# A change to a kernel

A Trainium2 kernel in raw Bass. Each change is traced through the code before it is run; then its result is given, and at the end why.

## The inputs

The reference program's inputs, by name, type and shape:

~~~text
x: float32 [4, 512, 512]
ctx_2048: float32 [4, 1024, 512]
L0_xattn_Wq: float32 [512, 512]
L0_xattn_Wg: float32 [512, 512]
L0_xattn_bg: float32 [512]
L0_xattn_Wkv: float32 [1024, 512]
L0_xattn_Wo: float32 [512, 512]
L0_ffn_Wr: float32 [512, 8]
L0_ffn_We: float32 [8, 512, 512]
L0_ffn_be: float32 [8, 512]
~~~

## The kernel

This version passes the check below. Parts that the changes do not touch are left out, as marked.

~~~python
from contextlib import ExitStack
import concourse.bass as bass
from concourse import mybir
F32 = mybir.dt.float32
F32R = mybir.dt.float32r
BF16 = mybir.dt.bfloat16
U32 = mybir.dt.uint32
I32 = mybir.dt.int32
ALU = mybir.AluOpType
ACT = mybir.ActivationFunctionType
AX_X = mybir.AxisListType.X
P = 128
HEADS = 16
ATTN_EPS = 1e-6
NORM_EPS = 1e-5
def xattn_moe_kernel(nc, x, ctx_in, wq_t, wg_t, bg, wkv_t, wo_t, wr, we, be, out):
    B, L, D = x.shape
    S = ctx_in.shape[1]
    E = we.shape[0]
    KT = D // P
    ST = S // P
    TT = L // P
    G = D // P
    HG = HEADS // G
    HD = D // HEADS
    CW = P + HG
    assert L == D == 512 and ST == 8 and TT == KT == 4 and E == 8
    GROUP_TILES = ((B - 1) * TT, TT)
    ROWS = [n * P + P for n in GROUP_TILES]
    TILES = [2 * n + E - 1 for n in GROUP_TILES]
    FIRST = [0, TILES[0]]
    M_ALL = sum(TILES)
    NQ = B * TT
    xs_dram = [nc.dram_tensor(f"xs{g}", [E * ROWS[g], D], F32, kind="Internal").ap() for g in range(2)]
    y_dram = [nc.dram_tensor(f"y{g}", [TILES[g] * P, D], F32, kind="Internal").ap() for g in range(2)]
    x2_dram = nc.dram_tensor("x2_rows", [B * L, D], F32, kind="Internal").ap()
    out_rows = out.rearrange("b l d -> (b l) d")
    with ExitStack() as stack:
        def sb(name, shape, dt=F32):
            return stack.enter_context(nc.sbuf_tensor(name, shape, dt))
        def sem(name):
            return stack.enter_context(nc.semaphore(name))
        R = sb("R", [P, 2 * E, KT, D], F32R)
        WK, WV, WQ, WG, WO = range(5)
        def w_hi(n):
            return R[:, 2 + 2 * n, :, :]
        def w_lo(n):
            return R[:, 3 + 2 * n, :, :]
        xT_hi, xT_lo = R[:, 12, :, :], R[:, 13, :, :]
        ctxT_hi = R[:, 14, 0:2, :].rearrange("p s (k c) -> p s k c", k=KT)
        ctxT_lo = R[:, 14, 2:4, :].rearrange("p s (k c) -> p s k c", k=KT)
        agT_hi = R[:, 15, 0:2, :].rearrange("p s (k c) -> p s k c", k=KT)
        agT_lo = R[:, 15, 2:4, :].rearrange("p s (k c) -> p s k c", k=KT)
        aux = sb("aux", [P, 4, D], F32R)
        xsT_hi = aux[:, 0:2, :].rearrange("p s (k c) -> p s k c", k=KT)
        xsT_lo = aux[:, 2:4, :].rearrange("p s (k c) -> p s k c", k=KT)
        wraw = sb("wraw", [P, 2, KT, D])
        w_raw = [wraw[:, 0, :, :], wraw[:, 1, :, :]]
        x_raw = wraw[:, 1, :, :]
        e_raw = wraw[:, 0, :, :]
        BUF = 4 * D + G * 2 * CW + 2 * D
        buf = sb("buf", [P, BUF])
        ctx_raw = buf[:, 0:4 * D].rearrange("p (s t d) -> p s t d", s=2, t=2)
        vones = buf[:, 4 * D:4 * D + 2 * G * CW].rearrange("p (s g c) -> p s g c", s=2, g=G)
# ... lines 65 to 84 left out
        before = sb("before", [P, P], BF16)
# ... lines 86 to 129 left out
        tp = [stack.enter_context(nc.psum_tensor(f"tp{i}", [P, KT, P], F32)) for i in range(2)]
        pj = [stack.enter_context(nc.psum_tensor(f"pj{i}", [P, D], F32)) for i in range(4)]
        kvb = [stack.enter_context(nc.psum_tensor(f"kvb{i}", [P, D], F32)) for i in range(2)]
# ... lines 133 to 139 left out
        scattered = [sem(f"scattered{i}") for i in range(TT)]
        padded = [sem(f"padded{g}") for g in range(2)]
        xs_loaded = [sem(f"xs_loaded{i}") for i in range(2)]
        y_stored = [sem(f"y_stored{i}") for i in range(2)]
        gathered = [sem(f"gathered{i}") for i in range(4)]
        x2r_loaded = [sem(f"x2r_loaded{i}") for i in range(2)]
        x2r_late = [sem(f"x2r_late{i}") for i in range(4)]
        out_stored = [sem(f"out_stored{i}") for i in range(4)]
        e_loaded = [sem(f"e_loaded{i}") for i in range(2)]
        consts, zeroed = sem("consts"), sem("zeroed")
        w_high, w_low = sem("w_high"), sem("w_low")
        e_high, we_ready = sem("e_high"), sem("we_ready")
        planned = sem("planned")
        half_combined = sem("half_combined")
        gidx_done, combined = sem("gidx_done"), sem("combined")
        dve_step, pool_step = sem("dve_step"), sem("pool_step")
        dve_passed, pool_passed = sem("dve_passed"), sem("pool_passed")
        PER = {
            "t_c": ST, "h_c": ST, "l_c": ST, "t_x": TT, "h_x": TT, "l_x": TT, "t_a": TT, "h_a": TT, "l_a": TT,
            "t_z": TT, "h_z": TT, "k": ST, "v": ST, "kv": ST, "q": G, "g": TT, "at": TT, "wo": TT,
            "logit": TT, "prefix": TT, "expk": ST, "khat": ST, "v_copied": ST, "kvbd": 1,
            "expq": G, "qhat": G, "biased": TT, "gate": TT, "mean_x": 1, "scale_x": 1, "xn": TT, "ag": TT,
            "x2": TT, "mean_x2": TT, "scale_x2": TT, "x2n": TT, "logit_copied": TT, "gap": TT, "egap": TT, "picked": TT,
            "ranked": TT, "slot": TT,
        }
        SEMS = {name: sem(name) for name in PER}
        def nth(name, b, i):
            return (b + 1) * PER[name] + i + 1
        MOE = {name: sem(name) for name in ("t_m", "h_m", "l_m", "m_done", "y_copied")}
        def mth(m):
            return m + 3
        KEYS = []
        turn_before = {1: ("z", 0), 2: ("z", 1), 3: ("z", 2), 4: ("z", 3), 6: ("x", 0), 7: ("x", 1)}
        logits = {1: 0, 2: 1, 3: 2, 4: 3}
        prefixes = {2: 0, 3: 1, 4: 2, 5: 3}
        for i in range(ST):
            KEYS += [("T", *turn_before[i])] if i in turn_before else []
            KEYS += [("P", "k", i), ("T", "c", i + 1) if i + 1 < ST else ("T", "x", 2), ("P", "v", i)]
            KEYS += [("L", "", logits[i])] if i in logits else []
# ... lines 179 to 182 left out
        QUERIES = [("Q", "", g) for g in range(G)]
# ... lines 184 to 186 left out
        TP_USES, PJ_USES = [], []
        for step, kind, i in KEYS + QUERIES:
# ... lines 189 to 194 left out
        TP_USES = TP_USES[-1:] + TP_USES[:-1]
        assert TP_USES[0] == ("l_c", 0, 0) and len(TP_USES) % 2 == 0 and len(PJ_USES) % 4 == 0
        def place(uses, name, i, second=0):
            return [use[:2] for use in uses].index((name, i)) + second
        def tp_bank(name, i):
            return tp[place(TP_USES, name, i) % 2]
        def halves(kind, i):
            if kind == "x":
                return xT_hi[:, :, i * P:(i + 1) * P], xT_lo[:, :, i * P:(i + 1) * P]
            hi, lo = (ctxT_hi, ctxT_lo) if kind == "c" else (agT_hi, agT_lo)
            return hi[:, i % 2, :, :], lo[:, i % 2, :, :]
        def pj_bank(name, i, second=0):
            return pj[place(PJ_USES, name, i, second) % 4]
        CHUNKS = {}
        for step, kind, i in KEYS:
# ... lines 210 to 212 left out
        def chunk_loaded(u):
            return w_loaded[u if u < 2 * KT else 2 * KT + u // KT - 2]
        def tiles(m):
            return [("T", "m", m + 1), ("M", "", m)]
        START = tiles(0) + [("T", "z", 0), ("T", "z", 1)] + tiles(1) + [("L", "", 0), ("T", "z", 2)] + tiles(2)
# ... lines 218 to 221 left out
        N_COMB = GROUP_TILES[0]
        LOOP2 = M_ALL - N_COMB
        assert (FIRST[1] - LOOP1) % 2 == 0 and N_COMB == 12 and LOOP2 % 2 == 0 and LOOP2 > FIRST[1]
        def res_tile(c):
            return x2r[:, bass.ds(c, 1), :].rearrange("p a d -> p (a d)")
        block = stack.enter_context(nc.Block())
        @block.sync
        def _(sp):
            srcs = [wkv_t[:, 0:D], wkv_t[:, D:2 * D], wq_t, wg_t, wo_t]
            def load_w_chunks(n):
                for k in range(KT):
                    sp.dma_start(w_raw[n][:, k, :], srcs[n][k * P:(k + 1) * P, :]).then_inc(chunk_loaded(KT * n + k), 16)
            def load_w(n):
                sp.dma_start(w_raw[n], srcs[n].rearrange("(k p) d -> p k d", p=P)).then_inc(chunk_loaded(KT * n), 16)
            def ctx_pair(b, j):
                sp.wait_ge(SEMS["t_c"], nth("t_c", b, 2 * j - 3))
                sp.dma_start(ctx_raw[:, j % 2, :, :],
                             ctx_in[b, 2 * j * P:(2 * j + 2) * P, :].rearrange("(t p) d -> p t d", p=P)).then_inc(ctx_loaded[j % 2], 16)
            def store_x2(b):
                sp.wait_ge(SEMS["x2"], nth("x2", b, TT - 1))
                sp.dma_start(x2_dram[bass.ds(b * L, L), :].rearrange("(t p) d -> p t d", p=P), x2[:, :, :]).then_inc(x2_stored, 16)
            def load_x(b):
                sp.dma_start(x_raw, x[b, :, :].rearrange("(t p) d -> p t d", p=P)).then_inc(x_loaded, 16)
# ... lines 245 to 259 left out
            with sp.Fori(0, B - 1) as b:
# ... lines 261 to 265 left out
                ctx_pair(b + 1, 3)
            def load_tile(g, m, slot):
                row = sp.value_load(tile_row[0:1, bass.ds(m, 1)], min_val=0, max_val=E * ROWS[g] - P)
                sp.wait_ge(MOE["t_m"], mth(m - 2))
                sp.dma_start(xs_raw[:, slot, :], xs_dram[g][bass.ds(row, P), :]).then_inc(xs_loaded[slot], 16)
            def pad(g, e, src):
                row = sp.value_load(pad_row[0:1, g, bass.ds(e, 1)], min_val=0, max_val=E * ROWS[g] - P)
                sp.dma_start(xs_dram[g][bass.ds(row, P), :], src).then_inc(padded[g], 16)
            def load_x2r(c, n, loaded):
                sp.dma_start(x2r[:, c % 8:c % 8 + n, :], x2_dram[c * P:(c + n) * P, :].rearrange("(t p) d -> p t d", p=P)).then_inc(loaded, 16)
            PAIRS = (FIRST[1] - 3) // 2
            sp.wait_ge(planned, 1)
            sp.wait_ge(zeroed, 1)
            with sp.Fori(0, E) as e:
                pad(0, e, zeros[:, :])
            sp.wait_ge(padded[0], 16 * E)
            for t in range(TT):
                sp.wait_ge(scattered[t], 32 * (B - 1))
            load_tile(0, 0, 0)
            load_tile(0, 1, 1)
            sp.wait_ge(SEMS["qhat"], nth("qhat", B - 1, G - 1))
            for e in range(E):
                sp.dma_start(be_all[:, e, :], be[e:e + 1, :].broadcast_to((P, D))).then_inc(be_loaded, 16)
            load_tile(0, 2, 0)
            sp.wait_ge(x2_stored, 16 * B)
            sp.wait_ge(SEMS["x2"], nth("x2", B - 1, TT - 1))
            load_x2r(4, 4, x2r_loaded[1])
            with sp.Fori(0, PAIRS - 4) as h:
                load_tile(0, 2 * h + 3, 1)
                load_tile(0, 2 * h + 4, 0)
            sp.wait_ge(planned, 2)
            sp.wait_ge(zeroed, 2)
            for m in range(FIRST[1] - E, FIRST[1]):
                load_tile(0, m, m % 2)
                e = m - (FIRST[1] - E)
                pad(1, e, bias[:, :])
                if e == 4:
                    sp.wait_ge(we_ready, 2 * E)
                if e >= 4:
                    load_x2r(e - 4, 1, x2r_loaded[0])
            sp.wait_ge(padded[1], 16 * E)
            for t in range(TT):
                sp.wait_ge(scattered[t], 32 * B)
            for m in range(FIRST[1], LOOP2):
                load_tile(1, m, m % 2)
            with sp.Fori(0, 3) as h:
                for s in range(2):
# ... lines 313 to 320 left out
        def _(pool):
# ... lines 322 to 328 left out
            def link(ins):
                n_step[0] += 1
                ins.then_inc(pool_step, 1)
                pool.wait_ge(pool_step, n_step[2] * n_step[1] + n_step[0])
            def passed():
                pool.sem_inc(pool_passed, 1)
            nc.gpsimd.memset(zeros[:, :], 0.0).then_inc(zeroed, 1)
            link(nc.gpsimd.memset(ident[:, :], 0.0))
            link(nc.gpsimd.affine_select(out=ident[:, :], in_=ident[:, :], compare_op=ALU.not_equal, fill=1.0,
                                         base=0, pattern=[[-1, P]], channel_multiplier=1))
            link(nc.gpsimd.memset(full[1], 1.0))
            nc.gpsimd.memset(vones[:, :, :, P:CW], 1.0).then_inc(consts, 1)
            nc.gpsimd.memset(mhalf[:, :], -0.5).then_inc(consts, 1)
            nc.gpsimd.memset(nt[:, 0:1], 0.0).then_inc(consts, 1)
            nc.gpsimd.memset(run[:, :, :], 0.0).then_inc(consts, 1)
            nc.gpsimd.iota(iota8[:, :], pattern=[[1, E]], base=0, channel_multiplier=0,
                           allow_small_or_imprecise_dtypes=True).then_inc(consts, 1)
# ... lines 346 to 360 left out
            link(nc.gpsimd.affine_select(out=below[:, :, :], in_=below[:, :, :], compare_op=ALU.is_ge, fill=1.0,
                                         base=0, pattern=[[-1, E], [1, E]], channel_multiplier=0))
            nc.gpsimd.tensor_copy(before[:, :], full[0]).then_inc(consts, 1)
            nc.gpsimd.tensor_copy(ones[:, :], full[1]).then_inc(consts, 1)
            def scatter(g, b, t):
                pool.wait_ge(SEMS["slot"], nth("slot", b, t))
                passed()
                for j in range(2):
                    nc.gpsimd.indirect_dma_start(out=xs_dram[g][:, :], out_offset=bass.IndirectOffsetOnAxis(ap=xidx[:, t, j:j + 1], axis=0),
                                                 in_=xn[t], in_offset=None).then_inc(scattered[t], 16)
            def scale(k, t0, n, name, b, i):
                pool.wait_ge(SEMS["mean" + name], nth("mean" + name, b, i))
                passed()
                link(nc.gpsimd.tensor_tensor(rstd[:, k, t0:t0 + n], rstd[:, k, t0:t0 + n], mhalf[:, 0:n], ALU.pow))
                nc.gpsimd.tensor_tensor(shift[:, k, t0:t0 + n], shift[:, k, t0:t0 + n], rstd[:, k, t0:t0 + n],
                                        ALU.mult).then_inc(SEMS["scale" + name], 1)
            def load_expert(e, h):
                pool.dma_start(e_raw[:, 2 * h:2 * h + 2, :],
                               we[e, h * 2 * P:(h + 1) * 2 * P, :].rearrange("(k p) f -> p k f", p=P)).then_inc(e_loaded[h], 16)
            def cut_expert(e, h):
                ks = slice(2 * h, 2 * h + 2)
                pool.wait_ge(e_loaded[h], 16 * (e + 1))
                nc.gpsimd.tensor_copy(R[:, 2 * e, ks, :], e_raw[:, ks, :]).then_inc(e_high, 1)
                pool.wait_ge(e_high, 2 * e + h + 1)
                nc.gpsimd.tensor_tensor(R[:, 2 * e + 1, ks, :], e_raw[:, ks, :], R[:, 2 * e, ks, :].bitcast(F32),
                                        ALU.subtract).then_inc(we_ready, 1)
                if e + 1 < E:
                    pool.wait_ge(we_ready, 2 * e + h + 1)
                    load_expert(e + 1, h)
            scale(0, 0, TT, "_x", 0, 0)
            pool.wait_ge(w_low, 5 * KT)
            load_expert(0, 0)
            load_expert(0, 1)
            cut_expert(0, 0)
            cut_expert(0, 1)
            start, per = n_step[0], TT + 1
            with pool.Fori(0, B - 1) as b:
                n_step[1:] = [per, b]
                for t in range(TT):
                    scale(1, t, 1, "_x2", b, t)
                scatter(0, b, 0)
                scatter(0, b, 1)
                scale(0, 0, TT, "_x", b + 1, 0)
                scatter(0, b, 2)
                scatter(0, b, 3)
                assert n_step[0] == start + per
            n_step[:] = [start + per * (B - 1), 0, 0]
            last = B - 1
            pool.wait_ge(SEMS["v"], nth("v", last, ST - 1))
            for h in range(4):
                cut_expert(1 + h // 2, h % 2)
            for t in range(TT):
                scale(1, t, 1, "_x2", last, t)
            pool.wait_ge(SEMS["wo"], nth("wo", last, TT - 1))
            nc.gpsimd.memset(bias[:, :], 0.0).then_inc(zeroed, 1)
            for e in range(3, E):
                for h in range(2):
                    cut_expert(e, h)
            for t in range(TT):
                scatter(1, last, t)
            def gather(g, c, slot):
                pool.wait_ge(gidx_done, c + 1)
                pool.wait_ge(combined, c + 1)
                passed()
                for j in range(2):
                    nc.gpsimd.indirect_dma_start(out=yg[slot][j], out_offset=None, in_=y_dram[g][:, :],
                                                 in_offset=bass.IndirectOffsetOnAxis(ap=gidx[:, slot, j:j + 1], axis=0)).then_inc(gathered[slot], 16)
            def y_ready(g):
                n = FIRST[g] + TILES[g]
                pool.wait_ge(y_stored[0], 16 + 16 * ((n + 1) // 2))
                pool.wait_ge(y_stored[1], 16 + 16 * (n // 2))
            for t in range(TT):
                pool.wait_ge(scattered[t], 32 * B)
            y_ready(0)
            with pool.Fori(0, N_COMB // 4) as h:
# ... lines 436 to 441 left out
        def _(act):
# ... lines 443 to 445 left out
            def high_w(u):
                act.wait_ge(chunk_loaded(u), 16)
                nc.scalar.copy(w_hi(u // KT)[:, u % KT, :], w_raw[u // KT][:, u % KT, :]).then_inc(w_high, 1)
            def high(kind, b, i, src=None):
                if kind == "c":
                    act.wait_ge(SEMS["v"], nth("v", b, i - 2))
                if kind == "a":
                    act.wait_ge(SEMS["wo"], nth("wo", b, i - 2))
                dst = x2T[:, i, :, :] if kind == "z" else halves(kind, i)[0]
                act.wait_ge(SEMS["t_" + kind], nth("t_" + kind, b, i))
                src = src if src is not None else tp_bank("h_z" if kind == "z" else "l_" + kind, i)[:, :, :]
                nc.scalar.copy(dst, src).then_inc(SEMS["h_" + kind], 1)
            LAST = B - 1
            def exp_gap(b, t):
                act.wait_ge(SEMS["gap"], nth("gap", b, t))
                nc.scalar.activation(egap[:, :], gap[:, :], ACT.Exp).then_inc(SEMS["egap"], 1)
            def norm(k, t, name, b, src):
                nc.scalar.activation(xn[t], src, ACT.Identity, bias=shift[:, k, t:t + 1], scale=rstd[:, k, t:t + 1]).then_inc(SEMS[name], 1)
            def norm_x(b, t, before_):
                act.wait_ge(SEMS["scale_x"], nth("scale_x", b, 0))
                if before_ is not None:
                    act.wait_ge(scattered[t], 32 * before_ + 32)
                    act.wait_ge(SEMS["t_z"], nth("t_z", before_, t))
                norm(0, t, "xn", b, x_raw[:, t, :])
            def norm_x2(b, t):
                act.wait_ge(SEMS["scale_x2"], nth("scale_x2", b, t))
                if t >= 2:
                    act.wait_ge(SEMS["t_a"], nth("t_a", b, t))
                norm(1, t, "x2n", b, x2[:, t, :])
            def keys(b, before_):
                for step, kind, i in KEYS:
                    if before_ is None and (step, i) in CHUNKS and kind in ("", "z"):
                        high_w(CHUNKS[step, i])
                    elif step == "T":
                        high(kind, b if kind != "z" else before_, i)
                    elif step == "P" and kind == "k":
                        act.wait_ge(SEMS["k"], nth("k", b, i))
                        act.wait_ge(SEMS["kv"], nth("kv", b, i - 2))
                        nc.scalar.activation(khat[:, i % 2, :], pj_bank("expk", i)[:, :], ACT.Relu)
                        act.wait_ge(SEMS["khat"], nth("khat", b, i - 2)) if i >= 2 else act.wait_ge(SEMS["qhat"], nth("qhat", b, i - 2))
                        nc.scalar.activation(expk[:, i % 2, :], pj_bank("expk", i)[:, :], ACT.Exp).then_inc(SEMS["expk"], 1)
                    elif step == "P":
                        act.wait_ge(SEMS["v"], nth("v", b, i))
                        act.wait_ge(SEMS["kv"], nth("kv", b, i - 2))
                        nc.scalar.copy(vones[:, i % 2, :, 0:P], pj_bank("v_copied", i)[:, :].rearrange("p (g c) -> p g c", g=G)).then_inc(SEMS["v_copied"], 1)
                        if i == 0 and before_ is not None:
                            norm_x2(before_, TT - 1)
                        if i in (4, 5):
                            norm_x(b, i - 4, before_)
                        if i == 6:
                            norm_x(b, 2, before_)
                            norm_x(b, 3, before_)
                    elif step == "L":
                        exp_gap(before_, i)
            def queries(b):
                for step, kind, i in QUERIES:
                    if step == "T" and kind == "c":
                        if b is LAST:
                            high_m(0, 0)
                        else:
                            high("c", b + 1, 0)
                    elif step == "T":
                        high(kind, b, i)
                    elif step == "Q":
                        act.wait_ge(SEMS["q"], nth("q", b, i))
                        nc.scalar.activation(qhat[:, i, :], pj_bank("expq", i)[:, :], ACT.Relu)
                        act.wait_ge(SEMS["qhat"], nth("qhat", b, i - 2)) if i >= 2 else act.wait_ge(SEMS["khat"], nth("khat", b, ST + i - 2))
                        nc.scalar.activation(expq[:, i % 2, :], pj_bank("expq", i)[:, :], ACT.Exp).then_inc(SEMS["expq"], 1)
                    elif step == "G":
                        act.wait_ge(SEMS["biased"], nth("biased", b, i))
                        nc.scalar.activation(gate[:, i, :], gate[:, i, :], ACT.Sigmoid).then_inc(SEMS["gate"], 1)
                    elif step == "O" and i >= 1:
                        norm_x2(b, i - 1)
            def high_m(m, slot):
                act.wait_ge(MOE["t_m"], mth(m))
                act.wait_ge(MOE["m_done"], mth(m - 2))
                nc.scalar.copy(xsT_hi[:, slot, :, :], tp[slot][:, :, :]).then_inc(MOE["h_m"], 1)
            act.wait_ge(zeroed, 1)
            nc.scalar.activation(egap[:, :], zeros[:, 0:1], ACT.Exp)
            high_w(0)
            high("c", 0, 0)
            for u in range(1, 2 * KT):
                high_w(u)
            keys(0, None)
            with act.Fori(0, B - 1) as b:
# ... lines 531 to 533 left out
            def store_y(g, m, slot):
                act.wait_ge(MOE["y_copied"], mth(m))
                act.dma_start(y_dram[g][bass.ds((m - FIRST[g]) * P, P), :], y_sb[slot]).then_inc(y_stored[slot], 16)
            def store_out(c, slot, res):
                act.wait_ge(combined, c + 5)
                act.dma_start(out_rows[bass.ds(c * P, P), :], res).then_inc(out_stored[slot], 16)
            for step, kind, i in START:
                if step == "T" and kind == "m":
# ... lines 542 to 574 left out
        def _(dve):
# ... lines 576 to 581 left out
            def link(ins):
                n_step[0] += 1
                ins.then_inc(dve_step, 1)
                dve.wait_ge(dve_step, n_step[2] * n_step[1] + n_step[0])
            def passed():
                dve.sem_inc(dve_passed, 1)
            def low_w(u):
                dve.wait_ge(w_high, u + 1)
                nc.vector.tensor_tensor(w_lo(u // KT)[:, u % KT, :], w_raw[u // KT][:, u % KT, :], w_hi(u // KT)[:, u % KT, :].bitcast(F32),
                                        ALU.subtract).then_inc(w_low, 1)
            LAST = B - 1
            def low(kind, b, i):
                hi, lo = halves(kind, i)
                dve.wait_ge(SEMS["h_" + kind], nth("h_" + kind, b, i))
                nc.vector.tensor_tensor(lo, tp_bank("l_" + kind, i)[:, :, :], hi.bitcast(F32), ALU.subtract).then_inc(SEMS["l_" + kind], 1)
            def low_m(m, slot):
                dve.wait_ge(MOE["h_m"], mth(m))
                nc.vector.tensor_tensor(xsT_lo[:, slot, :, :], tp[slot][:, :, :], xsT_hi[:, slot, :, :].bitcast(F32), ALU.subtract).then_inc(MOE["l_m"], 1)
            def stats_x(b, t):
                if t == 0:
                    dve.wait_ge(x_loaded, b * 16 + 16)
                link(nc.vector.bn_stats(stats[:, :], x_raw[:, t, :]))
                passed()
                agg = nc.vector.bn_aggr(mv[:, 0, t, :], stats[:, :])
                link(agg)
                if t == TT - 1:
                    centre(0, 0, TT, "mean_x")
            def centre(k, t0, n, name):
                nc.vector.tensor_scalar(shift[:, k, t0:t0 + n], mv[:, k, t0:t0 + n, 0], -1.0, None, ALU.mult)
                nc.vector.tensor_scalar(rstd[:, k, t0:t0 + n], mv[:, k, t0:t0 + n, 1], NORM_EPS, None, ALU.add).then_inc(SEMS[name], 1)
            def pick_two(b, t, bank):
# ... lines 613 to 617 left out
                link(nc.vector.max(top[:, :], lg[:, :]))
                nc.vector.tensor_tensor(gap[:, :], top[:, 1:2], top[:, 0:1], ALU.subtract).then_inc(SEMS["gap"], 1)
                link(nc.vector.max_index(idx8[:, :], top[:, :], lg[:, :]))
                link(nc.vector.tensor_copy(idf[:, t, :], idx8[:, :]))
# ... lines 622 to 642 left out
            def keys(b, before_):
                for step, kind, i in KEYS:
                    if before_ is None and (step, i) in CHUNKS and kind in ("", "z"):
                        low_w(CHUNKS[step, i])
                    elif step == "T" and kind != "z":
                        low(kind, b, i)
                    elif step == "P" and kind == "k":
                        dve.wait_ge(SEMS["expk"], nth("expk", b, i))
                        nc.vector.scalar_tensor_tensor(khat[:, i % 2, :], expk[:, i % 2, :], 1.0, khat[:, i % 2, :],
                                                       ALU.min, ALU.add).then_inc(SEMS["khat"], 1)
                    elif step == "P":
                        if i in (2, 3):
                            stats_x(b, 2 * i - 4)
                            stats_x(b, 2 * i - 3)
                    elif step == "L":
                        pick_two(before_, i, pj_bank("logit_copied", i))
                    elif step == "K":
                        rank_two(0, before_, i, pj_bank("ranked", i))
                dve.wait_ge(SEMS["kv"], nth("kv", b, ST - 1))
                for h in range(2):
                    m = mask[:, :].rearrange("p (a c) -> p a c", a=1).broadcast_to((P, 2, CW))
                    last = nc.vector.tensor_tensor(kvbd[:, 2 * h:2 * h + 2, :], kvp[h], m, ALU.mult)
                last.then_inc(SEMS["kvbd"], 1)
            def attend(b, t):
                banks = [pj_bank("ag", t, h) for h in range(2)]
# ... lines 668 to 673 left out
                link(nc.vector.reciprocal(z[:, t % 2, :], den[:, t % 2, :]))
                dve.wait_ge(SEMS["t_a"], nth("t_a", b, t - 2)) if t >= 2 else dve.wait_ge(SEMS["t_x"], nth("t_x", b, TT - 1))
                for h in range(2):
                    for g in range(2):
# ... lines 678 to 683 left out
                nc.vector.tensor_tensor(num[:, t % 2, :], num[:, t % 2, :], gate[:, t, :], ALU.mult).then_inc(SEMS["ag"], 1)
            def residual(b, t):
                dve.wait_ge(SEMS["wo"], nth("wo", b, t))
                nc.vector.tensor_tensor(x2[:, t, :], pj_bank("x2", t)[:, :], x_raw[:, t, :], ALU.add).then_inc(SEMS["x2"], 1)
                dve.wait_ge(SEMS["x2"], nth("x2", b, t))
                link(nc.vector.bn_stats(stats[:, :], x2[:, t, :]))
                passed()
                link(nc.vector.bn_aggr(mv[:, 1, t, :], stats[:, :]))
                centre(1, t, 1, "mean_x2")
            def queries(b):
                for step, kind, i in QUERIES:
                    if step == "T" and kind == "c":
                        if b is LAST:
                            low_m(0, 0)
                        else:
                            low("c", b + 1, 0)
                    elif step == "T":
                        low(kind, b, i)
                    elif step == "Q":
                        dve.wait_ge(SEMS["expq"], nth("expq", b, i))
                        nc.vector.scalar_tensor_tensor(qhat[:, i, :], expq[:, i % 2, :], 1.0, qhat[:, i, :],
                                                       ALU.min, ALU.add).then_inc(SEMS["qhat"], 1)
                    elif step == "G":
                        if i == 0:
                            dve.wait_ge(x2_stored, b * 16 + 16)
                            dve.wait_ge(SEMS["x2n"], nth("x2n", b, -1))
                        dve.wait_ge(SEMS["g"], nth("g", b, i))
                        nc.vector.tensor_tensor(gate[:, i, :], pj_bank("biased", i)[:, :], bias[:, :], ALU.add).then_inc(SEMS["biased"], 1)
                    elif step == "A":
                        attend(b, i)
                    elif step == "O":
                        residual(b, i)
            def index(c, slot):
                nc.vector.tensor_scalar(gidx[:, slot, :], yslot[:, bass.ds(c, 1), :].rearrange("p a j -> p (a j)"), 1.0, None, ALU.mult).then_inc(gidx_done, 1)
            def plan(g, tmp):
                T, N, q0 = TILES[g], GROUP_TILES[g], g * GROUP_TILES[0]
                big = tmp[:, 0:T * E].rearrange("p (t e) -> p t e", t=T)
                def over(ap, n):
                    return ap.rearrange("p (a e) -> p a e", a=1).broadcast_to((P, n, E))
                def each(ap, n):
                    return ap.rearrange("p (a e) -> p a e", e=1).broadcast_to((P, ap.shape[1], n))
                nc.vector.scalar_tensor_tensor(pad_row[:, g, :], iota8[:, :], float(ROWS[g]), run[:, g, :], ALU.mult, ALU.add)
                cmp_ = tmp[:, 0:E * N].rearrange("p (e t) -> p e t", e=E)
                link(nc.vector.tensor_tensor(cmp_, each(run[:, g, :], N),
                                             steps[:, 0:N].rearrange("p (a t) -> p a t", a=1).broadcast_to((P, E, N)), ALU.is_gt))
                link(nc.vector.tensor_reduce(nt[:, 1:1 + E], cmp_, AX_X, ALU.add))
                sq = tmp[:, 0:E * E].rearrange("p (e f) -> p e f", e=E)
                link(nc.vector.tensor_tensor(sq, below[:, :, :], over(nt[:, 1:1 + E], E), ALU.mult))
                link(nc.vector.tensor_reduce(tb[:, :], sq, AX_X, ALU.add))
                link(nc.vector.tensor_tensor(last_t[:, :], tb[:, E - 1:E], nt[:, E:E + 1], ALU.add))
                link(nc.vector.tensor_scalar(last_t[:, :], last_t[:, :], 1.0, None, ALU.subtract))
                yield
                link(nc.vector.tensor_scalar(tile_t[:, 0:T], iota_t[:, 0:T], last_t[:, 0:1], None, ALU.min))
                link(nc.vector.tensor_tensor(big, each(tile_t[:, 0:T], E), over(tb[:, :], T), ALU.is_ge))
                link(nc.vector.tensor_reduce(tile_e[:, 0:T], big, AX_X, ALU.add))
                link(nc.vector.tensor_scalar(tile_e[:, 0:T], tile_e[:, 0:T], 1.0, None, ALU.subtract))
                link(nc.vector.tensor_tensor(big, big, over(nt[:, 0:E], T), ALU.mult))
                link(nc.vector.tensor_reduce(tile_b[:, 0:T], big, AX_X, ALU.add))
                link(nc.vector.tensor_tensor(tile_t[:, 0:T], tile_t[:, 0:T], tile_b[:, 0:T], ALU.subtract))
                nc.vector.tensor_copy(tile_expert[:, FIRST[g]:FIRST[g] + T], tile_e[:, 0:T])
                link(nc.vector.tensor_scalar(tile_b[:, 0:T], tile_e[:, 0:T], float(ROWS[g]), None, ALU.mult))
                link(nc.vector.scalar_tensor_tensor(tile_row[:, FIRST[g]:FIRST[g] + T], tile_t[:, 0:T], float(P), tile_b[:, 0:T], ALU.mult, ALU.add))
                yield
                tok = tmp[:, 0:2 * N * E].rearrange("p (q e) -> p q e", e=E)
                ys = yslot[:, q0:q0 + N, :].rearrange("p q j -> p (q j)")
                link(nc.vector.tensor_tensor(tok, onehot[:, q0:q0 + N, :, :].rearrange("p q j e -> p (q j) e"), over(tb[:, :], 2 * N), ALU.mult))
                link(nc.vector.tensor_reduce(ys, tok, AX_X, ALU.add))
                nc.vector.scalar_tensor_tensor(ys, ys, float(P), rank[:, q0:q0 + N, :].rearrange("p q j -> p (q j)"), ALU.mult, ALU.add).then_inc(planned, 1)
                dve.wait_ge(planned, g + 1)
# ... lines 753 to 757 left out
            dve.wait_ge(consts, 9)
            keys(0, None)
            start, per = n_step[0], 2 * TT + 2 * TT + 8 * TT + 4 * TT + 3 * TT
            with dve.Fori(0, B - 1) as b:
                n_step[1:] = [per, b]
                queries(b)
                keys(b + 1, b)
                assert n_step[0] == start + per, (n_step, start, per)
            n_step[:] = [start + per * (B - 1), 0, 0]
            for _ in plan(0, vones.rearrange("p s g c -> p (s g c)")):
                pass
            for c in range(4):
                index(c, c)
            queries(B - 1)
            def copy_y(m, slot, n):
                e = dve.value_load(tile_expert[0:1, bass.ds(m, 1)], min_val=0, max_val=E - 1)
                dve.wait_ge(MOE["m_done"], mth(m))
                dve.wait_ge(y_stored[slot], 16 * n + 16)
                nc.vector.tensor_tensor(y_sb[slot], pj[slot][:, :], be_all[:, bass.ds(e, 1), :].rearrange("p a d -> p (a d)"), ALU.add).then_inc(MOE["y_copied"], 1)
            def combine(c, slot, n, res, following=True):
                w = [wts[:, bass.ds(c, 1), j:j + 1].rearrange("p a j -> p (a j)") for j in range(2)]
                dve.wait_ge(gathered[slot], 32 * n + 32)
                nc.vector.scalar_tensor_tensor(res, yg[slot][0], w[0], res, ALU.mult, ALU.add).then_inc(half_combined, 1)
                if following:
                    index(c + 4, slot)
                dve.wait_ge(half_combined, c + 1)
                nc.vector.scalar_tensor_tensor(res, yg[slot][1], w[1], res, ALU.mult, ALU.add).then_inc(combined, 1)
# ... lines 785 to 824 left out
        def _(pe):
# ... lines 826 to 830 left out
            LAST = B - 1
            def free(uses, banks, b, name, i, second=0):
                n = place(uses, name, i, second)
                b = b - uses[n][2]
                was, j, off = uses[n - len(banks)]
                pe.wait_ge(SEMS[was], nth(was, (b if n >= len(banks) else b - 1) + off, j))
                return banks[n % len(banks)]
            def turn(kind, b, i, src, bank=None):
                if bank is None:
                    bank = free(TP_USES, tp, b, "h_z" if kind == "z" else "l_" + kind, i)
                for k in range(KT):
                    last = nc.tensor.transpose(bank[:, k, :], src[:, k * P:(k + 1) * P], ident[:, :])
                last.then_inc(SEMS["t_" + kind], 1)
            def three(bank, s_hi, s_lo, m_hi, m_lo, chunk0=None):
                for k in range(KT):
                    if chunk0 is not None:
                        pe.wait_ge(w_low, chunk0 + k + 1)
                    nc.tensor.matmul(bank[:, :], s_hi(k), m_hi(k), start=(k == 0), stop=False)
                    nc.tensor.matmul(bank[:, :], s_hi(k), m_lo(k), start=False, stop=False)
                    last = nc.tensor.matmul(bank[:, :], s_lo(k), m_hi(k), start=False, stop=(k == KT - 1))
                return last
            def logits_of(b, t, bank):
                pe.wait_ge(SEMS["h_z"], nth("h_z", b, t))
                for k in range(KT):
                    last = nc.tensor.matmul(bank[:, 0:E], x2T[:, t, k, :], wr_sb[:, k, :], start=(k == 0), stop=(k == KT - 1))
                last.then_inc(SEMS["logit"], 1)
            def prefix_of(b, t, bank):
                pe.wait_ge(SEMS["picked"], nth("picked", b, t))
                nc.tensor.matmul(bank[:, 0:E], before[:, :], members[:, t % 2, :], start=True, stop=True, skip_group_check=True)
                nc.tensor.matmul(bank[:, E:2 * E], ones[:, :], members[:, t % 2, :], start=True, stop=True,
                                 skip_group_check=True).then_inc(SEMS["prefix"], 1)
            def turn_c(b, i):
                pe.wait_ge(ctx_loaded[(i // 2) % 2], b * 32 + 16 * (i // 4 + 1))
                turn("c", b, i, ctx_raw[:, (i // 2) % 2, i % 2, :])
            def keys(b, before_):
                for step, kind, i in KEYS:
                    if before_ is None and (step, i) in CHUNKS and kind in ("", "z"):
                        continue
                    if step == "T" and kind == "c":
                        turn_c(b, i)
                    elif step == "T" and kind == "x":
                        pe.wait_ge(SEMS["xn"], nth("xn", b, i))
                        turn("x", b, i, xn[i])
                    elif step == "T":
                        pe.wait_ge(SEMS["x2n"], nth("x2n", before_, i))
                        turn("z", before_, i, xn[i])
                    elif step == "P":
                        if kind == "k":
                            pe.wait_ge(SEMS["l_c"], nth("l_c", b, i))
                        w = WK if kind == "k" else WV
                        three(free(PJ_USES, pj, b, "expk" if kind == "k" else "v_copied", i),
                              lambda k: ctxT_hi[:, i % 2, k, :], lambda k: ctxT_lo[:, i % 2, k, :],
                              lambda k: w_hi(w)[:, k, :], lambda k: w_lo(w)[:, k, :],
                              KT * w if before_ is None and i == 0 else None).then_inc(SEMS[kind], 1)
                    elif step == "L":
                        logits_of(before_, i, free(PJ_USES, pj, before_, "logit_copied", i))
                    elif step == "K":
                        prefix_of(before_, i, free(PJ_USES, pj, before_, "ranked", i))
                    elif step == "KV":
                        if before_ is None and i == 0:
                            pe.wait_ge(consts, 9)
                        pe.wait_ge(SEMS["khat"], nth("khat", b, i))
                        pe.wait_ge(SEMS["v_copied"], nth("v_copied", b, i))
                        if i == 0:
                            pe.wait_ge(SEMS["kvbd"], nth("kvbd", b, -1))
                        for g in range(G):
                            last = nc.tensor.matmul(kvp[g // 2][:, g % 2, :], khat[:, i % 2, g * P:(g + 1) * P], vones[:, i % 2, g, :],
                                                    start=(i == 0 and g % 2 == 0), stop=(i == ST - 1), skip_group_check=True)
                        last.then_inc(SEMS["kv"], 1)
            def turn_m(m, slot, n):
                pe.wait_ge(xs_loaded[slot], 16 * n + 16)
                pe.wait_ge(MOE["l_m"], mth(m - 2))
                for k in range(KT):
                    last = nc.tensor.transpose(tp[slot][:, k, :], xs_raw[:, slot, k * P:(k + 1) * P], ident[:, :])
                last.then_inc(MOE["t_m"], 1)
            def queries(b):
                for step, kind, i in QUERIES:
                    if step == "Q":
                        if i == 0:
                            pe.wait_ge(SEMS["l_x"], nth("l_x", b, TT - 1))
                        three(free(PJ_USES, pj, b, "expq", i), lambda k: w_hi(WQ)[:, k, i * P:(i + 1) * P], lambda k: w_lo(WQ)[:, k, i * P:(i + 1) * P],
                              lambda k: xT_hi[:, k, :], lambda k: xT_lo[:, k, :]).then_inc(SEMS["q"], 1)
                    elif step == "G":
                        three(free(PJ_USES, pj, b, "biased", i), lambda k: xT_hi[:, k, i * P:(i + 1) * P], lambda k: xT_lo[:, k, i * P:(i + 1) * P],
                              lambda k: w_hi(WG)[:, k, :], lambda k: w_lo(WG)[:, k, :]).then_inc(SEMS["g"], 1)
                    elif step == "A":
                        if i == 0:
                            pe.wait_ge(SEMS["kvbd"], nth("kvbd", b, 0))
                            pe.wait_ge(SEMS["qhat"], nth("qhat", b, G - 1))
                        for h in range(2):
                            bank = free(PJ_USES, pj, b, "ag", i, h)
                            for g in range(2 * h, 2 * h + 2):
                                last = nc.tensor.matmul(bank[:, (g % 2) * CW:(g % 2 + 1) * CW], qhat[:, g, i * P:(i + 1) * P], kvbd[:, g, :],
                                                        start=True, stop=True, skip_group_check=True)
                        last.then_inc(SEMS["at"], 1)
                    elif step == "T" and kind == "c":
                        if b is LAST:
                            pe.wait_ge(SEMS["l_a"], nth("l_a", LAST, 2))
                            turn_m(0, 0, 0)
                        else:
                            turn_c(b + 1, 0)
                    elif step == "T":
                        pe.wait_ge(SEMS["ag"], nth("ag", b, i))
                        turn("a", b, i, num[:, i % 2, :])
                    elif step == "O":
                        pe.wait_ge(SEMS["l_a"], nth("l_a", b, i))
                        three(free(PJ_USES, pj, b, "x2", i), lambda k: agT_hi[:, i % 2, k, :], lambda k: agT_lo[:, i % 2, k, :],
                              lambda k: w_hi(WO)[:, k, :], lambda k: w_lo(WO)[:, k, :]).then_inc(SEMS["wo"], 1)
# ... lines 939 to 946 left out
            def expert(m, slot):
                e = pe.value_load(tile_expert[0:1, bass.ds(m, 1)], min_val=0, max_val=E - 1)
                pe.wait_ge(we_ready, 2 * e + 2)
                pe.wait_ge(MOE["l_m"], mth(m))
                pe.wait_ge(MOE["y_copied"], mth(m - 2))
                def part(block_of, k):
                    return R[:, bass.ds(block_of, 1), k, :].rearrange("p a d -> p (a d)")
                three(pj[slot], lambda k: xsT_hi[:, slot, k, :], lambda k: xsT_lo[:, slot, k, :],
                      lambda k: part(2 * e, k), lambda k: part(2 * e + 1, k)).then_inc(MOE["m_done"], 1)
# ... lines 956 to 989 left out
_INS = ["x", "ctx_2048", "L0_xattn_Wq", "L0_xattn_Wg", "L0_xattn_bg", "L0_xattn_Wkv", "L0_xattn_Wo",
        "L0_ffn_Wr", "L0_ffn_We", "L0_ffn_be"]
_TURNED = {"L0_xattn_Wq", "L0_xattn_Wg", "L0_xattn_Wkv", "L0_xattn_Wo"}
_OUTS = [((4, 512, 512), "float32")]
def kernel(**inputs):
# ... lines 995 to 1000 left out
    for name in _INS:
        a = _np.ascontiguousarray(_np.asarray(inputs[name]).T if name in _TURNED else inputs[name])
        arrays[f"in_{name}_dram"] = a
        args.append(nc.dram_tensor(f"in_{name}_dram", a.shape, _mybir.dt.from_np(a.dtype), kind="ExternalInput").ap())
    for i, (shape, dtype) in enumerate(_OUTS):
        dt = _mybir.dt.from_np(_np.dtype(dtype))
        args.append(nc.dram_tensor(f"out_{i}_dram", shape, dt, kind="ExternalOutput").ap())
# ... lines 1008 to 1012 left out
~~~

## The check

Each version is built for the chip and then run in the instruction-level simulator with its race detector on. The run must end, and the outputs must be finite and agree with the reference within bounds. A version can fail by a data race, a semaphore race, a deadlock, NaN or inf, wrong values, a read of memory that it has not written, or a refusal by the build. The simulator fills memory that was never written with NaN and refuses most reads of bytes that still belong to an earlier tile.

## Change 1, to the kernel above

~~~diff
--- before.py
+++ after.py
@@ -33,6 +33,7 @@
     NQ = B * TT
     xs_dram = [nc.dram_tensor(f"xs{g}", [E * ROWS[g], D], F32, kind="Internal").ap() for g in range(2)]
     y_dram = [nc.dram_tensor(f"y{g}", [TILES[g] * P, D], F32, kind="Internal").ap() for g in range(2)]
+    wx_dram = nc.dram_tensor("we_halves", [E, P, 2 * KT * D], F32, kind="Internal").ap()
     x2_dram = nc.dram_tensor("x2_rows", [B * L, D], F32, kind="Internal").ap()
     out_rows = out.rearrange("b l d -> (b l) d")
     with ExitStack() as stack:
@@ -42,11 +43,12 @@
             return stack.enter_context(nc.semaphore(name))
         R = sb("R", [P, 2 * E, KT, D], F32R)
         WK, WV, WQ, WG, WO = range(5)
+        W_AT = [2, 4, 6, 8, 12]
         def w_hi(n):
-            return R[:, 2 + 2 * n, :, :]
+            return R[:, W_AT[n], :, :]
         def w_lo(n):
-            return R[:, 3 + 2 * n, :, :]
-        xT_hi, xT_lo = R[:, 12, :, :], R[:, 13, :, :]
+            return R[:, W_AT[n] + 1, :, :]
+        xT_hi, xT_lo = R[:, 10, :, :], R[:, 11, :, :]
         ctxT_hi = R[:, 14, 0:2, :].rearrange("p s (k c) -> p s k c", k=KT)
         ctxT_lo = R[:, 14, 2:4, :].rearrange("p s (k c) -> p s k c", k=KT)
         agT_hi = R[:, 15, 0:2, :].rearrange("p s (k c) -> p s k c", k=KT)
@@ -146,6 +148,8 @@
         x2r_late = [sem(f"x2r_late{i}") for i in range(4)]
         out_stored = [sem(f"out_stored{i}") for i in range(4)]
         e_loaded = [sem(f"e_loaded{i}") for i in range(2)]
+        wx_loaded = [sem(f"wx_loaded{e}") for e in range(1, E)]
+        wx_low, wx_stored = sem("wx_low"), sem("wx_stored")
         consts, zeroed = sem("consts"), sem("zeroed")
         w_high, w_low = sem("w_high"), sem("w_low")
         e_high, we_ready = sem("e_high"), sem("we_ready")
@@ -166,6 +170,7 @@
         def nth(name, b, i):
             return (b + 1) * PER[name] + i + 1
         MOE = {name: sem(name) for name in ("t_m", "h_m", "l_m", "m_done", "y_copied")}
+        FIRST_TILE = 0
         def mth(m):
             return m + 3
         KEYS = []
@@ -273,7 +278,15 @@
                 sp.dma_start(xs_dram[g][bass.ds(row, P), :], src).then_inc(padded[g], 16)
             def load_x2r(c, n, loaded):
                 sp.dma_start(x2r[:, c % 8:c % 8 + n, :], x2_dram[c * P:(c + n) * P, :].rearrange("(t p) d -> p t d", p=P)).then_inc(loaded, 16)
+            def load_halves(e):
+                sp.dma_start(R[:, 2 * e:2 * e + 2, :, :].rearrange("p a k d -> p (a k d)").bitcast(F32), wx_dram[e, :, :]).then_inc(wx_loaded[e - 1], 16)
             PAIRS = (FIRST[1] - 3) // 2
+            sp.wait_ge(wx_stored, 16 * 2 * (E - 1))
+            sp.wait_ge(SEMS["v"], nth("v", B - 1, ST - 1))
+            load_halves(1)
+            load_halves(2)
+            sp.wait_ge(SEMS["q"], nth("q", B - 1, G - 1))
+            load_halves(3)
             sp.wait_ge(planned, 1)
             sp.wait_ge(zeroed, 1)
             with sp.Fori(0, E) as e:
@@ -286,11 +299,19 @@
             sp.wait_ge(SEMS["qhat"], nth("qhat", B - 1, G - 1))
             for e in range(E):
                 sp.dma_start(be_all[:, e, :], be[e:e + 1, :].broadcast_to((P, D))).then_inc(be_loaded, 16)
+            sp.wait_ge(SEMS["g"], nth("g", B - 1, TT - 1))
+            load_halves(4)
+            load_halves(5)
             load_tile(0, 2, 0)
+            sp.wait_ge(SEMS["wo"], nth("wo", B - 1, TT - 1))
+            load_tile(0, 3, 1)
+            load_halves(6)
+            load_tile(0, 4, 0)
+            load_halves(7)
             sp.wait_ge(x2_stored, 16 * B)
             sp.wait_ge(SEMS["x2"], nth("x2", B - 1, TT - 1))
             load_x2r(4, 4, x2r_loaded[1])
-            with sp.Fori(0, PAIRS - 4) as h:
+            with sp.Fori(1, PAIRS - 4) as h:
                 load_tile(0, 2 * h + 3, 1)
                 load_tile(0, 2 * h + 4, 0)
             sp.wait_ge(planned, 2)
@@ -299,8 +320,6 @@
                 load_tile(0, m, m % 2)
                 e = m - (FIRST[1] - E)
                 pad(1, e, bias[:, :])
-                if e == 4:
-                    sp.wait_ge(we_ready, 2 * E)
                 if e >= 4:
                     load_x2r(e - 4, 1, x2r_loaded[0])
             sp.wait_ge(padded[1], 16 * E)
@@ -377,45 +396,76 @@
             def load_expert(e, h):
                 pool.dma_start(e_raw[:, 2 * h:2 * h + 2, :],
                                we[e, h * 2 * P:(h + 1) * 2 * P, :].rearrange("(k p) f -> p k f", p=P)).then_inc(e_loaded[h], 16)
-            def cut_expert(e, h):
+            def load_expert_at(e, h):
+                pool.dma_start(e_raw[:, 2 * h:2 * h + 2, :],
+                               we[bass.ds(e, 1), h * 2 * P:(h + 1) * 2 * P, :].rearrange("a (k p) f -> p (a k) f", p=P)).then_inc(e_loaded[h], 16)
+            def cut_first(h):
                 ks = slice(2 * h, 2 * h + 2)
-                pool.wait_ge(e_loaded[h], 16 * (e + 1))
-                nc.gpsimd.tensor_copy(R[:, 2 * e, ks, :], e_raw[:, ks, :]).then_inc(e_high, 1)
+                pool.wait_ge(e_loaded[h], 16)
+                nc.gpsimd.tensor_copy(R[:, 0, ks, :], e_raw[:, ks, :]).then_inc(e_high, 1)
+                pool.wait_ge(e_high, h + 1)
+                nc.gpsimd.tensor_tensor(R[:, 1, ks, :], e_raw[:, ks, :], R[:, 0, ks, :].bitcast(F32),
+                                        ALU.subtract).then_inc(we_ready, 1)
+                pool.wait_ge(we_ready, h + 1)
+            def cut_to_dram(e, h):
+                ks = slice(2 * h, 2 * h + 2)
+                u = 2 * e - 2 + h
+                pool.wait_ge(e_loaded[h], 16 * e + 16)
+                pool.wait_ge(wx_stored, 16 * u)
+                passed()
+                nc.gpsimd.tensor_copy(aux[:, 0:2, :], e_raw[:, ks, :]).then_inc(e_high, 1)
                 pool.wait_ge(e_high, 2 * e + h + 1)
-                nc.gpsimd.tensor_tensor(R[:, 2 * e + 1, ks, :], e_raw[:, ks, :], R[:, 2 * e, ks, :].bitcast(F32),
-                                        ALU.subtract).then_inc(we_ready, 1)
-                if e + 1 < E:
-                    pool.wait_ge(we_ready, 2 * e + h + 1)
-                    load_expert(e + 1, h)
+                nc.gpsimd.tensor_tensor(aux[:, 2:4, :], e_raw[:, ks, :], aux[:, 0:2, :].bitcast(F32),
+                                        ALU.subtract).then_inc(wx_low, 1)
+                pool.wait_ge(wx_low, u + 1)
+                passed()
+                pool.dma_start(wx_dram[bass.ds(e, 1), :, :].rearrange("x p (a k d) -> p (x a) k d", a=2, k=KT)[:, :, ks, :],
+                               aux[:, :, :].rearrange("p (a k) d -> p a k d", a=2).bitcast(F32)).then_inc(wx_stored, 16)
             scale(0, 0, TT, "_x", 0, 0)
             pool.wait_ge(w_low, 5 * KT)
             load_expert(0, 0)
             load_expert(0, 1)
-            cut_expert(0, 0)
-            cut_expert(0, 1)
+            cut_first(0)
+            load_expert(1, 0)
+            cut_first(1)
+            load_expert(1, 1)
+            cut_to_dram(1, 0)
+            cut_to_dram(1, 1)
             start, per = n_step[0], TT + 1
             with pool.Fori(0, B - 1) as b:
                 n_step[1:] = [per, b]
+                load_expert_at(2 * b + 2, 0)
+                load_expert_at(2 * b + 2, 1)
+                cut_to_dram(2 * b + 2, 0)
+                load_expert_at(2 * b + 3, 0)
+                cut_to_dram(2 * b + 2, 1)
+                load_expert_at(2 * b + 3, 1)
                 for t in range(TT):
                     scale(1, t, 1, "_x2", b, t)
+                cut_to_dram(2 * b + 3, 0)
                 scatter(0, b, 0)
                 scatter(0, b, 1)
                 scale(0, 0, TT, "_x", b + 1, 0)
                 scatter(0, b, 2)
                 scatter(0, b, 3)
+                cut_to_dram(2 * b + 3, 1)
                 assert n_step[0] == start + per
             n_step[:] = [start + per * (B - 1), 0, 0]
             last = B - 1
-            pool.wait_ge(SEMS["v"], nth("v", last, ST - 1))
-            for h in range(4):
-                cut_expert(1 + h // 2, h % 2)
+            def halves_in(e):
+                pool.wait_ge(wx_loaded[e - 1], 16)
+                pool.sem_inc(we_ready, 2)
+            halves_in(1)
             for t in range(TT):
                 scale(1, t, 1, "_x2", last, t)
+            halves_in(2)
+            halves_in(3)
+            halves_in(4)
             pool.wait_ge(SEMS["wo"], nth("wo", last, TT - 1))
             nc.gpsimd.memset(bias[:, :], 0.0).then_inc(zeroed, 1)
-            for e in range(3, E):
-                for h in range(2):
-                    cut_expert(e, h)
+            halves_in(5)
+            halves_in(6)
+            halves_in(7)
             for t in range(TT):
                 scatter(1, last, t)
             def gather(g, c, slot):
@@ -518,6 +568,8 @@
                         norm_x2(b, i - 1)
             def high_m(m, slot):
                 act.wait_ge(MOE["t_m"], mth(m))
+                if m is FIRST_TILE:
+                    act.wait_ge(wx_stored, 16 * 2 * (E - 1))
                 act.wait_ge(MOE["m_done"], mth(m - 2))
                 nc.scalar.copy(xsT_hi[:, slot, :, :], tp[slot][:, :, :]).then_inc(MOE["h_m"], 1)
             act.wait_ge(zeroed, 1)
@@ -690,7 +742,7 @@
                 passed()
                 link(nc.vector.bn_aggr(mv[:, 1, t, :], stats[:, :]))
                 centre(1, t, 1, "mean_x2")
-            def queries(b):
+            def queries(b, planning=()):
                 for step, kind, i in QUERIES:
                     if step == "T" and kind == "c":
                         if b is LAST:
@@ -703,6 +755,7 @@
                         dve.wait_ge(SEMS["expq"], nth("expq", b, i))
                         nc.vector.scalar_tensor_tensor(qhat[:, i, :], expq[:, i % 2, :], 1.0, qhat[:, i, :],
                                                        ALU.min, ALU.add).then_inc(SEMS["qhat"], 1)
+                        next(planning, None) if b is LAST else None
                     elif step == "G":
                         if i == 0:
                             dve.wait_ge(x2_stored, b * 16 + 16)
@@ -764,11 +817,9 @@
                 keys(b + 1, b)
                 assert n_step[0] == start + per, (n_step, start, per)
             n_step[:] = [start + per * (B - 1), 0, 0]
-            for _ in plan(0, vones.rearrange("p s g c -> p (s g c)")):
-                pass
+            queries(B - 1, plan(0, vones.rearrange("p s g c -> p (s g c)")))
             for c in range(4):
                 index(c, c)
-            queries(B - 1)
             def copy_y(m, slot, n):
                 e = dve.value_load(tile_expert[0:1, bass.ds(m, 1)], min_val=0, max_val=E - 1)
                 dve.wait_ge(MOE["m_done"], mth(m))
~~~

### Trace

1. Hunks in diff order.
 - New DRAM tensor `wx_dram`, [8, 128, 4096] F32.
 - `W_AT = [2, 4, 6, 8, 12]`: WO moves to R blocks 12-13 and xT to 10-11.
 - Semaphores `wx_loaded` (7), `wx_low` and `wx_stored`.
 - `FIRST_TILE = 0`.
 - SP: `load_halves(1..7)`, each behind an attention count; tiles 3 and 4 are peeled and the Fori starts at 1; the wait on `we_ready` 2*E goes.
 - Pool: `cut_first` for expert 0 and `cut_to_dram` for experts 1..7 through `aux`; `halves_in` raises `we_ready` by 2.
 - ACT: `high_m` for tile 0 waits for `wx_stored` 224.
 - DVE: `plan(0)` is stepped inside `queries(LAST)`, and `index` moves after it.

2. Constants. B=4, E=8, KT=TT=G=4, ST=8. GROUP_TILES=(12,4), TILES=[31,15], FIRST=[0,31], PAIRS=14. The old Fori(0,10) loaded tiles 3..22; the new one has h=1..9 and loads 5..22, with 3 and 4 by hand. The following `range(23, 31)` continues, so each tile is loaded once, in the same slot.

3. Do two residents of R now overlap? WK 2-3, WV 4-5, WQ 6-7, WG 8-9, xT 10-11, WO 12-13, ctxT 14, agT 15, and expert 0 in 0-1. All are disjoint. Lines 65-84, which may place further views, are left out; no printed line names block 10 or 12 other than through these helpers.

4. Is each expert block dead before `load_halves(e)` overwrites it?
 - Experts 1 and 2 (WK, WV): SP waits for `nth("v", 3, 7)` = 40. "P k 7" is issued before "P v 7", and the Trainium skill's TensorE page says matmuls start and complete in program order, so both weights have been read.
 - Expert 3 (WQ) waits for q(3,3).
 - Expert 4 (WG) and 5 (xT) wait for g(3,3), with q already waited for. xT's readers are the Q and G matmuls only.
 - Expert 6 (WO) and 7 (ctxT, agT) wait for wo(3,3). agT's last reader is step O. ctxT's last readers are the key and value matmuls, and in the last batch `("T", "c")` becomes tile 0, so ctxT is not rewritten.
 
 Each load is behind its last reader.

5. Pool counts. `cut_first(0)` and `cut_first(1)` take `e_high` and `we_ready` to 2. `cut_to_dram(1,0)`: u=0, `e_loaded[0]` 32, `e_high` 3, `wx_low` 1. `cut_to_dram(1,1)`: u=1, `wx_stored` 16, `e_high` 4, `wx_low` 2. Loop trip b=0: e=2 gives u=2,3 and e=3 gives u=4,5. Middle trip b=1: e=4,5, u=6..9. Last trip b=2: e=6,7, u=10..13. The final `e_high` wait is 16 and `wx_stored` ends at 14*16=224 = 16*2*(E-1). All waits are met by increments that exist.

6. Can two DMAs share a semaphore in flight? The next store follows `pool.wait_ge(wx_stored, 16 * u)`, so every earlier store has landed. Each `e_loaded[h]` load is issued after the previous contents of that half were cut, which follows the preceding wait on that semaphore. Each `wx_loaded` belongs to one DMA. No count can be filled by another transfer.

7. Is `e_raw` overwritten while read? In the loop, `load_expert_at(2 * b + 3, 0)` follows `cut_to_dram(2 * b + 2, 0)`, which ends after `pool.wait_ge(wx_low, u + 1)`; that increment rides on the subtraction, the last reader of that half. Half 1 is the same. At the head of a trip the prior `cut_to_dram(2b+1, ·)` has passed its wait too. Expert 0's halves are covered by `pool.wait_ge(we_ready, h + 1)`. GpSimd instructions do not order one another across cores, but the copy and the subtraction are split by the `e_high` wait.

8. Is `aux` safe? Each copy into `aux[:, 0:2, :]` waits for the previous store. The first MoE write is `high_m(0, 0)`: m is the int 0, so `m is FIRST_TILE` holds and ACT waits for 224. `low_m` follows `h_m`, and later tiles follow on ACT. Any weight staging there would have ended at `w_low` 5*KT, waited for before Pool starts. Closed for the printed users.

9. Layout. DRAM row p holds (a k d). The store puts `aux[0:2]` at a=0 and `aux[2:4]` at a=1, k in `ks`. `load_halves` writes R[2e+a, k, d], and `expert` reads `part(2 * e, k)` and `part(2 * e + 1, k)`. Both halves h fill all k before SP's wait. Expert 0 of `wx_dram` is never written and never read.

10. Does merging a size-1 axis such as `(x a)` or `(a k)` with a foreign stride build? `R[:, bass.ds(block_of, 1), k, :].rearrange("p a d -> p (a d)")` already merges a count of 1 with stride 2048 against 512 elements, so unit axes fold. The DMAs bitcast the SBUF side to F32, so neither end casts; the Trainium skill says a float32r destination always casts, which is legal on GpSimd queues only, and SP's `load_halves` avoids that. Whether the builder wants a float32r producer for matmul inputs is not shown; the values are already float32r results carried bit for bit.

11. The removed wait on `we_ready` 16 stood before `load_x2r(e - 4, ...)` into slots 0..3. If those slots alias `e_raw`, is it still drained? SP waited for `wx_stored` 224 before, which follows Pool's last subtraction. Slots 4..7 keep their wait on x2. Closed.

12. Deadlock on SP. Its first new wait, `wx_stored` 224, needs the Pool loop, whose last cut follows scatter(0,2,3) and slot(2,3), made in keys(3,2); none needs SP after its loop. Once that wait is met, `v` and `q` need PE, ACT and DVE only. `planned` 1 now comes inside `queries(LAST)`: the two printed yields mean the third `next` reaches the increment, if lines 753-757 add none before their end; there are four Q steps. Tile 0's turn waits for l_a(LAST,2), well after the Q steps, so SP can load it.

13. Deadlock on Pool against SP. `halves_in(1)` precedes the last x2 scales and needs v only. `halves_in(2..4)` need q, planned, padded[0], scattered 96 (Pool's loop is done) and g. `halves_in(6)` needs tile 1 turned, the first entry of START. `load_halves(7)` stands behind tile 2 turned, which in START follows expert(0). That needs `we_ready` 2e+2 of tile 0's expert, at most 14 before load 7. Would tile 0 belong to expert 7? Tiles are sorted by expert, so only if 0..6 were empty. T z 0 and T z 1 need x2n, whose scales precede `halves_in(2)`. No cycle.

14. `we_ready` rises only on Pool: 2 after the waited cuts, then +2 after each `wx_loaded` wait in expert order. A PE wait for 2e+2 thus implies every expert up to e has landed.

15. Plan interleaving. tmp is `vones`; DVE leaves keys(3) only after kv(3,7), so its readers are done. The largest view is 31*8=248 of 1056 floats. Both printed yields follow a `link`, and the links count in program order with n_step reset beforehand. `b is LAST` guards the `next`. `index` after `queries` still follows the planned wait. PE reads `tile_expert` after turn_m(0), hence after SP's planned wait.

16. Peeled `load_tile(0, 3, 1)` runs before the x2 waits it formerly followed. Slot 1 was already written by tile 1 earlier, and `t_m` of tile 1 guards reuse, so no new region is exposed.

17. Nine more semaphores bring the total to roughly 115; SBUF does not grow.

18. Weighing. No fault followed from the printed lines. The riskiest access is `load_halves(5)` over xT beside the G matmuls, closed by `sp.wait_ge(SEMS["g"], nth("g", B - 1, TT - 1))`; next is `aux`, closed by the `wx_stored` wait in `high_m`. Residual doubt lies in unseen aliases and float32r checks of the build. The forecast is a pass.

Verdict before the run: it passes the check (chance of passing: 80 in 100).

### Result

The version passed the check. It also gave the right result on a Trainium2 chip.

## Why change 1 passed

A near version was refused by the build:

~~~text
ValueError: only gpsimd can initiate dmas that cast (dtypes that differ, or float32r to float32r), but attempted to cast in_=AP(tensor=DRamTensorHandle(name='we_halves', shape=VecI64([8, 128, 4096]), dtype=dt.float32r, base_partition=0, manual_sbuf_range=None, manual_base_name=None, donated_from=None), offset=524288, ap=[[4096, 128], [1, 4096]], const_val=None, runtime_checks=(), dep_tracking_offset=None) to out=AP(tensor=SBTensorHandle(name='R', shape=VecI64([128, 16, 4, 512]), dtype=dt.float32r, base_partition=0, manual_sbuf_range=None, manual_base_name=None, donated_from=None), offset=4096, ap=[[32768, 128], [1, 4096]], const_val=None, runtime_checks=(), dep_tracking_offset=None)
[cut]
~~~

From that version to this one (the hunks that bear on the fault; 3 others are left out):

~~~diff
--- before.py
+++ after.py
@@ -34,5 +34,5 @@
     xs_dram = [nc.dram_tensor(f"xs{g}", [E * ROWS[g], D], F32, kind="Internal").ap() for g in range(2)]
     y_dram = [nc.dram_tensor(f"y{g}", [TILES[g] * P, D], F32, kind="Internal").ap() for g in range(2)]
-    wx_dram = nc.dram_tensor("we_halves", [E, P, 2 * KT * D], F32R, kind="Internal").ap()
+    wx_dram = nc.dram_tensor("we_halves", [E, P, 2 * KT * D], F32, kind="Internal").ap()
     x2_dram = nc.dram_tensor("x2_rows", [B * L, D], F32, kind="Internal").ap()
     out_rows = out.rearrange("b l d -> (b l) d")
@@ -280,7 +280,7 @@
                 sp.dma_start(x2r[:, c % 8:c % 8 + n, :], x2_dram[c * P:(c + n) * P, :].rearrange("(t p) d -> p t d", p=P)).then_inc(loaded, 16)
             def load_halves(e):
-                sp.dma_start(R[:, 2 * e:2 * e + 2, :, :].rearrange("p a k d -> p (a k d)"), wx_dram[e, :, :]).then_inc(wx_loaded[e - 1], 16)
+                sp.dma_start(R[:, 2 * e:2 * e + 2, :, :].rearrange("p a k d -> p (a k d)").bitcast(F32), wx_dram[e, :, :]).then_inc(wx_loaded[e - 1], 16)
             PAIRS = (FIRST[1] - 3) // 2
-            sp.wait_ge(wx_stored, 16 * 2 * (E - 1) + 16)
+            sp.wait_ge(wx_stored, 16 * 2 * (E - 1))
             sp.wait_ge(SEMS["v"], nth("v", B - 1, ST - 1))
             load_halves(1)
~~~

The build's message names the break directly: `in_` is `we_halves` with dtype float32r, `out` is `R` with dtype float32r, offset 4096, and "only gpsimd can initiate dmas that cast (dtypes that differ, or float32r to float32r)". Offset 524288 is 1 × 128 × 4096, so this is `load_halves(1)` on `sp`. The Trainium skill's DMA page states the same rule: a float32r source is read as float32, so a float32r destination always casts, and a cast is SWDGE only.

This version declares `wx_dram` as `F32` and puts `.bitcast(F32)` on the R side of `load_halves`, so both ends are float32 and SP may issue the copy. The values stay float32r results, because `cut_to_dram` wrote them through the F32R `aux`, whose store is also viewed as F32.

The near version's other differences, of which only the extra 16 in SP's wait on `wx_stored` is printed, were not reached by its run; what they would do is not run.

Beyond the build, the blocks of R are refilled safely because each `load_halves` sits behind its last reader, for instance `sp.wait_ge(SEMS["g"], nth("g", B - 1, TT - 1))` before xT is overwritten.

The trace in hindsight. Step 10 decided it: it cites the float32r cast rule and the bitcast. Step 4's 40 for `nth("v", 3, 7)` recounts: 4*8+7+1 = 40. Its "xT's readers are the Q and G matmuls only" is too wide: DVE's `low` also reads `xT_hi`, but PE waits for `l_x` before the first Q step, so the conclusion stands. Step 12's and 5's counts recount too: 14*16 = 224, `e_high` 16. Step 17, "Nine more semaphores": 7 + 2 = 9, right. Step 3 (lines 65-84), step 8 ("printed users") and step 12 (lines 753-757) rested on left-out lines; step 17's total of 115 was a rough estimate. The pass settles, for the build, the doubts on float32r producers and unit-axis folding, and, for the simulator, the one on aliases; the chip run gave right values.

To carry over. When a change stages float32r data through DRAM, check each DMA's two dtypes against its issuing queue: on SP, both ends must be viewed as one and the same dtype other than float32r (here float32), since a float32r destination counts as a cast that only GpSimd may issue.
